# A change to a kernel

A Trainium2 kernel in raw Bass. Each change is traced through the code before it is run; then its result is given, and at the end why.

## The inputs

From the reference program:

~~~python
kernel_name = 'mk_adj_resnorm_d2_adj_r2_e32a69'
~~~

The reference program's inputs, by name, type and shape:

~~~text
x: float32 [4096, 256]
adj: bool [4096, 4096]
L0_gnn_masked_x: float32 [4096, 256]
L0_gnn_Wlq: float32 [256, 256]
L0_gnn_Wlk: float32 [256, 256]
L0_gnn_Wlv: float32 [256, 256]
L0_gnn_blv: float32 [256]
L0_gnn_Wgq: float32 [256, 256]
L0_gnn_Wgk: float32 [256, 256]
L0_gnn_Wgv: float32 [256, 256]
L0_gnn_bgv: float32 [256]
L0_gnn_Wes: float32 [256, 1]
L0_gnn_Wev: float32 [256, 256]
L0_gnn_bev: float32 [256]
L1_gnn_Wq: float32 [256, 256]
L1_gnn_Wk: float32 [256, 256]
L1_gnn_Wv: float32 [256, 256]
~~~

## The kernel

This version passes the check below. Parts that the changes do not touch are left out, as marked.

~~~python
from contextlib import ExitStack
import concourse.bass as bass
from concourse import mybir
F32 = mybir.dt.float32
F32R = mybir.dt.float32r
BF16 = mybir.dt.bfloat16
U8 = mybir.dt.uint8
U16 = mybir.dt.uint16
ALU = mybir.AluOpType
ACT = mybir.ActivationFunctionType
AX = mybir.AxisListType
P = 128
N = 4096
D = 256
H = D // P
TILES = N // P
PAIRS = TILES // 2
CHUNK = 1024
CHUNKS = N // CHUNK
BANK = 512
GROUP = 4
GROUPS = TILES // GROUP
RING = 3
SLAB = 4
SCALE = float(D) ** -0.5
EPS = 1e-5
MASKED = (-1e9, -1e30)
# ... lines 28 to 45 stand in the diff
    with eng.Fori(1 - layer, count) as i:
        body(i)
def wait_used(eng, sem, value):
    if not isinstance(value, int) or value > 0:
        eng.wait_ge(sem, value)
def steps(eng, layer, step):
    first = Tile(layer, 0, 0)
    step(None, first, first.after(1))
    def body(pair):
        for par in range(2):
            cur = Tile(layer, pair, par)
# ... lines 57 to 64 stand in the diff
            return ctx.enter_context(nc.semaphore(name))
        size = {F32: 4, F32R: 4, BF16: 2, U8: 1, U16: 2}
        top = [-(-nc.sbuf_base // 32) * 32]
        def place(name, shape, dt, at=None):
            nbytes = size[dt]
            for d in shape[1:]:
                nbytes *= d
            where = top if at is None else at
            t = nc.alloc_sbuf_tensor_at(name, shape, dt, offset=where[0])
            where[0] += -(-nbytes // 32) * 32
            return t
        keys_hi = place("keys_hi", [P, H, N], F32R)
        keys_lo = place("keys_lo", [P, H, N], F32R)
        values_at = list(top)
        values = place("values", [P, TILES, 2 * D], F32R)
        probs_at = list(top)
        probs = place("probs", [P, 2, N], F32)
        ring_at = list(top)
        pt_hi = place("pt_hi", [P, RING, BANK], F32R)
# ... lines 84 to 91 stand in the diff
        edge_v = place("edge_v", [P, 2, D], F32)
# ... lines 93 to 95 left out
        w_ev = place("w_ev", [P, 2, H, D], F32R)
        w_q = place("w_q", [P, 2, H, D], F32R)
        ident = place("ident", [P, P], F32)
        u_bc = place("u_bc", [P, D], F32)
        wes_bc = place("wes_bc", [P, D], F32)
        gv_bc = place("gv_bc", [P, D], F32)
        bev_bc = place("bev_bc", [P, D], F32)
# ... lines 103 to 112 left out
        rstd = place("rstd", [P, 1], F32)
# ... lines 114 to 129 stand in the diff
        x_bar = place("x_bar", [P, H, P], F32, ring_at)
        gk = place("gk", [P, H, P], F32, ring_at)
        x_total = place("x_total", [P, H], F32, ring_at)
        ones_f = place("ones_f", [P, P], F32, ring_at)
        raw = {w: place(f"raw_{w}", [P, H, D], F32, values_at)
# ... lines 135 to 139 left out
        ps_scores = [psum(f"ps_scores{i}", CHUNK) for i in range(2)]
# ... lines 141 to 157 stand in the diff
        stored = [sem(f"stored{i}") for i in range(2)]
        const_set = sem("const_set")
        ident_set = sem("ident_set")
# ... lines 161 to 178 stand in the diff
        rt_mm = sem("rt_mm")
        rt_hi = sem("rt_hi")
        rt_lo = sem("rt_lo")
        q_mm = sem("q_mm")
        q_hi = sem("q_hi")
        q_lo = sem("q_lo")
        edge_mm = sem("edge_mm")
        edge_set = sem("edge_set")
        global_dot = sem("global_dot")
        edge_dot = sem("edge_dot")
        scores_mm = sem("scores_mm")
        mask_set = sem("mask_set")
# ... lines 191 to 193 left out
        pt_mm = sem("pt_mm")
# ... lines 195 to 199 left out
        epi_step = sem("epi_step")
# ... lines 201 to 207 stand in the diff
        @block.sync
# ... lines 209 to 243 stand in the diff
                    sp.dma_start(rows_max[:, t.par], masked_x[bass.ds(t.n * P, P), :]).then_inc(s, 16)
                    sp.dma_start(rows_res[:, t.par], x[bass.ds(t.n * P, P), :]).then_inc(s, 16)
                else:
                    sp.dma_start(rows_max[:, t.par], x1_pairs[bass.ds(t.pair * P, P), t.par * D:(t.par + 1) * D]
                                 ).then_inc(s, 16)
            def load_adj(t):
                sp.dma_start(adj8[:, t.par * N:(t.par + 1) * N], a["adj"][bass.ds(t.n * P, P), :]
                             ).then_inc(adj_in[t.par], 16)
            def load_adj_t(t, c):
# ... lines 253 to 294 stand in the diff
            pool.wait_ge(const_set, 1)
            nc.gpsimd.affine_select(out=ident[:], in_=ident[:], compare_op=ALU.not_equal, fill=1.0, base=0,
                                    pattern=[[-1, P]], channel_multiplier=1).then_inc(ident_set, 1)
            nc.gpsimd.memset(ones_f[:], 1.0).then_inc(ones_set, 1)
            nc.gpsimd.memset(f32(ones[:]), 1.0).then_inc(ones_set, 1)
# ... lines 300 to 302 left out
            def norm(t):
# ... lines 304 to 311 left out
                pool.wait_ge(normed, t.n + 1)
                if t.layer == 0:
                    to = x1[bass.ds(t.n * P, P), :]
                else:
                    to = out_pairs[bass.ds(t.pair * P, P), t.par * D:(t.par + 1) * D]
                nc.gpsimd.dma_start(to, out_rows[:, t.par]).then_inc(stored[t.par], 16)
            def step(cur, nxt, far):
# ... lines 319 to 331 stand in the diff
        @block.tensor
        def _(pe):
            def split_mm(dst, lhs, rhs, start=True, stop=True):
                terms = [(h, i, j) for h in range(H) for i, j in ((0, 0), (0, 1), (1, 0))]
                for n, (h, i, j) in enumerate(terms):
                    last = nc.tensor.matmul(dst, lhs(i, h), rhs(j, h), start=start and n == 0,
                                            stop=stop and n == len(terms) - 1)
                return last
            def transpose_w(dst, w):
                for h in range(H):
                    for k in range(H):
                        last = nc.tensor.transpose(dst[:, h * D + k * P:h * D + k * P + P],
# ... lines 344 to 352 stand in the diff
                for k in range(H):
                    last = nc.tensor.matmul(ps_scores[0][:, h * D:(h + 1) * D], raw["Wq"][:, k, h * P:(h + 1) * P],
                                            raw["Wk"][:, k, :], start=k == 0, stop=k == H - 1)
            last.then_inc(setup_mm, 1)
            pe.wait_ge(setup_lo, 2)
            for h in range(H):
                for k in range(H):
                    last = nc.tensor.matmul(ps_scores[1][:, h * D:(h + 1) * D], wlq_t[:, k, h * P:(h + 1) * P],
                                            wlk_t[:, k, :], start=k == 0, stop=k == H - 1)
# ... lines 362 to 417 stand in the diff
                last.then_inc(scores_mm, 1)
            def prob_transposes(t, g):
                if g % 2 == 0:
                    pe.wait_ge(exped, t.n * CHUNKS + (g // 2 + 1))
                for b in range(GROUP):
                    col = (g * GROUP + b) * P
                    last = nc.tensor.transpose(ps_t[g % 2][:, b * P:(b + 1) * P], probs[:, t.par, col:col + P],
                                               ident[:])
                last.then_inc(pt_mm, 1)
            def values_product(t, g):
                for b in range(GROUP):
# ... lines 429 to 431 left out
                    last = nc.tensor.matmul(ps_out[:, 0:D], pt_lo[:, g % RING, sl], values[:, j, 0:D],
                                            start=False, stop=j == TILES - 1, skip_group_check=True)
# ... lines 434 to 457 stand in the diff
                        pe.wait_ge(pt_lo_set, cur.n * GROUPS + (g + 1))
                        if g + 2 < GROUPS:
                            prob_transposes(cur, g + 2)
# ... lines 461 to 473 stand in the diff
                            last = nc.tensor.matmul(ps_proj[:, h * P:(h + 1) * P], wgk[:, k, h * P:(h + 1) * P],
                                                    x_bar[:, k], start=k == 0, stop=k == H - 1)
                    last.then_inc(global_mm, 1)
                    for k in range(H):
                        last = nc.tensor.matmul(ps_out[:, 0:D], x_bar[:, k], wgv[:, k], start=k == 0, stop=k == H - 1)
                    last.then_inc(global_mm, 1)
                    pe.wait_ge(global_set, 1)
                    for k in range(H):
# ... lines 482 to 498 stand in the diff
            act.wait_ge(setup_mm, 3)
            hi(wgq_t[:], ps_out[:]).then_inc(setup_hi, 1)
            act.wait_ge(setup_mm, 4)
            hi(w_v1[:, 0], ps_proj[:]).then_inc(setup_hi, 1)
            act.wait_ge(setup_mm, 5)
# ... lines 504 to 524 stand in the diff
                        act.wait_ge(adj_in[t.par], t.layer_loads())
# ... lines 526 to 529 left out
                nc.scalar.activation(mask[:, c], src, ACT.Copy, scale=-MASKED[t.layer], bias=MASKED[t.layer]
                                     ).then_inc(mask_set, 1)
            def next_mask(t, c):
                act.wait_ge(masked, t.n * CHUNKS + (c + 1 - CHUNKS))
                mask_chunk(t, c)
            def exp_chunk(t, c):
# ... lines 536 to 541 left out
                chunk = probs[:, t.par, c * CHUNK:(c + 1) * CHUNK]
# ... lines 543 to 553 stand in the diff
                    wait_used(act, out_read, t.n)
                else:
# ... lines 556 to 582 stand in the diff
                    exp_chunk(nxt, 1)
# ... lines 584 to 599 stand in the diff
            def lo(dst, src, hi_half):
                return nc.vector.tensor_tensor(dst, src, f32(hi_half), ALU.subtract)
            dve.wait_ge(setup_mm, 1)
            nc.vector.tensor_copy(wlq_t[:], ps_t[0][:]).then_inc(setup_lo, 1)
            dve.wait_ge(setup_mm, 2)
            nc.vector.tensor_copy(wlk_t[:], ps_t[1][:]).then_inc(setup_lo, 1)
            dve.wait_ge(setup_hi, 3)
            lo(w_v[:, 1], raw["Wlv"][:], w_v[:, 0]).then_inc(setup_lo, 1)
            lo(w_ev[:, 1], raw["Wev"][:], w_ev[:, 0]).then_inc(setup_lo, 1)
            lo(blv_lo[:], blv[:], blv_hi[:]).then_inc(setup_lo, 1)
            dve.wait_ge(setup_hi, 5)
            lo(w_v1[:, 1], ps_proj[:], w_v1[:, 0]).then_inc(setup_lo, 1)
            dve.wait_ge(setup_hi, 6)
            lo(w_q1[:, 1], ps_scores[0][:, 0:BANK], w_q1[:, 0]).then_inc(setup_lo, 1)
# ... lines 614 to 641 stand in the diff
                                            ).then_inc(mean_step, 1)
                dve.wait_ge(global_mm, 1)
                nc.vector.tensor_copy(gk[:], ps_proj[:, 0:D]).then_inc(global_set, 1)
                dve.wait_ge(biases_in, 16 * 5)
                dve.wait_ge(global_mm, 2)
                nc.vector.tensor_tensor(gv_bc[:], ps_out[:, 0:D], gv_bc[:], ALU.add).then_inc(global_set, 1)
                dve.wait_ge(global_mm, 3)
# ... lines 649 to 655 stand in the diff
                                                   scalar=0.0, op0=ALU.mult, op1=ALU.add,
# ... lines 657 to 673 stand in the diff
                                               in1=mask[:, c], scale=1.0, scalar=-3e38, op0=ALU.add, op1=ALU.max,
                                               accum_out=row_max[:, t.par, c:c + 1]).then_inc(masked, 1)
            def set_max(t):
                dve.wait_ge(masked, t.n * CHUNKS + CHUNKS)
                wait_used(dve, exped, t.n * CHUNKS - CHUNKS)
                nc.vector.tensor_reduce(neg_max[:, t.par:t.par + 1], row_max[:, t.par, 0:6 if t.layer == 0 else 5],
                                        AX.X, ALU.max, negate=True).then_inc(max_set, 1)
# ... lines 681 to 683 left out
            def epilogue(t):
# ... lines 685 to 726 left out
                dve.drain()
# ... lines 728 to 742 stand in the diff
                if nxt is not None:
                    mask_scores(nxt, 3)
# ... lines 745 to 761 stand in the diff
                    dve.wait_ge(w1_out, 32)
                else:
# ... lines 764 to 771 stand in the diff
        'L1_gnn_Wk', 'L1_gnn_Wv']
# ... lines 773 to 788 left out
~~~

## The check

Each version is built for the chip and then run in the instruction-level simulator with its race detector on. The run must end, and the outputs must be finite and agree with the reference within bounds. A version can fail by a data race, a semaphore race, a deadlock, NaN or inf, wrong values, a read of memory that it has not written, or a refusal by the build. The simulator fills memory that was never written with NaN and refuses most reads of bytes that still belong to an earlier tile. The race detector takes semaphore waits and drains, with what follows from them, as order. Queue order serves between TensorE's matmuls and transposes, except in the row-tile case below; on another engine it does not order a compute instruction's write after an earlier compute instruction's read, whatever the distance. It also counts as data races, when nothing orders them, two engines on one PSUM bank and 32-partition quadrant, reads included; two matmuls from different row tiles of one tiling mode into one bank and quadrant; and two Pool instructions in which different Q7 cores both read or both write the same 16 partitions, the cores being counted from each operand's start partition. A wait on an engine's compute instruction covers its earlier compute instructions. Most reads of SBUF or PSUM bytes last written under another tensor's name are refused, padding included.

## Change 1, to the kernel above

~~~diff
--- before.py
+++ after.py
@@ -28,18 +28,28 @@
 FLOOR = -1e29
 TINY = 1e-30
 EPI_STEPS = (7, 3)
-BODY = 2 * SLAB
+UNIT = 2
+UNITS = TILES // UNIT
+BODY = 2 * SLAB // UNIT
 class Tile:
     def __init__(self, layer, pair, par):
         self.layer, self.pair, self.par = layer, pair, par
         self.n = pair * 2 + (TILES * layer + par)
+        self.m = pair + PAIRS * layer
     def after(self, k):
         q = self.par + k
         return Tile(self.layer, self.pair + q // 2, q % 2)
     def loads(self, dmas=1):
-        return (self.pair + (PAIRS * self.layer + 1)) * (16 * dmas)
+        return (self.m + 1) * (16 * dmas)
     def layer_loads(self, dmas=1):
         return (self.pair + 1) * (16 * dmas)
+class Unit:
+    def __init__(self, layer, i, b):
+        self.layer, self.i, self.b, self.slot = layer, i, b, b % 2
+        self.u = i * BODY + b
+        self.n = i * BODY + (UNITS * layer + b)
+    def after(self):
+        return Unit(self.layer, self.i + (self.b + 1) // BODY, (self.b + 1) % BODY)
 def loop(eng, layer, count, body):
     if layer == 0:
         body(0)
@@ -57,8 +67,18 @@
             step(cur, cur.after(1), cur.after(2))
     loop(eng, layer, PAIRS - 1, body)
     cur = Tile(layer, PAIRS - 1, 0)
-    step(cur, cur.after(1), None)
+    step(cur, cur.after(1), Tile(1, 0, 0) if layer == 0 else None)
     step(cur.after(1), None, None)
+def units(eng, layer, step):
+    step(Unit(layer, 0, 0), None)
+    def body(i):
+        for b in range(BODY):
+            u = Unit(layer, i, b)
+            step(u.after(), u)
+    loop(eng, layer, UNITS // BODY - 1, body)
+    for b in range(BODY):
+        u = Unit(layer, UNITS // BODY - 1, b)
+        step(u.after() if b < BODY - 1 else None, u)
 def adj_resnorm(nc, a, out):
     with ExitStack() as ctx:
         def sem(name):
@@ -84,8 +104,8 @@
         pt_lo = place("pt_lo", [P, RING, BANK], F32R)
         adj8 = place("adj8", [P, 2 * N], U8)
         mask = place("mask", [P, CHUNKS, CHUNK], BF16)
-        q_split = place("q_split", [P, 2, 2, H, P], F32R)
-        r_split = place("r_split", [P, 2, 2, H, P], F32R)
+        q_split = place("q_split", [P, 2, H, 2 * P], F32R)
+        r_split = place("r_split", [P, 2, H, 2 * P], F32R)
         rows_q = place("rows_q", [P, 2, D], F32)
         rows_max = place("rows_max", [P, 2, D], F32)
         rows_res = place("rows_res", [P, 2, D], F32)
@@ -114,16 +134,15 @@
         minus_half = place("minus_half", [P, 1], F32)
         eps = place("eps", [P, 1], F32)
         w_v = place("w_v", [P, 2, H, D], F32R, probs_at)
+        slab = place("slab", [P, 2, SLAB, D], F32, probs_at)
+        x_hi = place("x_hi", [P, 2, H, UNIT * P], F32R, probs_at)
+        x_lo = place("x_lo", [P, 2, H, UNIT * P], F32R, probs_at)
         w_v1 = place("w_v1", [P, 2, H, D], F32R, probs_at)
         w_q1 = place("w_q1", [P, 2, H, D], F32R, probs_at)
-        slab = place("slab", [P, 2, SLAB, D], F32, probs_at)
-        x_hi = place("x_hi", [P, 2, H, P], F32R, probs_at)
-        x_lo = place("x_lo", [P, 2, H, P], F32R, probs_at)
         blv = place("blv", [1, D], F32, probs_at)
         blv_hi = place("blv_hi", [1, D], F32R, probs_at)
         blv_lo = place("blv_lo", [1, D], F32R, probs_at)
         ones = place("ones", [1, P], F32R, probs_at)
-        x_sums = place("x_sums", [P, TILES, H], F32, probs_at)
         wgk = place("wgk", [P, H, D], F32, ring_at)
         wgv = place("wgv", [P, H, D], F32, ring_at)
         wgq_t = place("wgq_t", [P, H, D], F32, ring_at)
@@ -141,17 +160,18 @@
         ps_t = [psum(f"ps_t{i}", BANK) for i in range(2)]
         ps_out = psum("ps_out", BANK)
         ps_proj = psum("ps_proj", BANK)
-        ps_value = [ps_scores[0][:, 0:D], ps_scores[1][:, 0:D]]
+        ps_value = [ps_scores[s][:, 0:BANK] for s in range(2)]
+        ps_sum = [ps_out[:, 0:1], ps_scores[0][:, BANK:BANK + 1]]
         x1 = nc.dram_tensor("x1_rows", (N, D), F32).ap()
         w1_kept = nc.dram_tensor("w1_kept", (2, P, 2 * H * D), F32).ap()
         x1_pairs = x1.rearrange("(n two) d -> n (two d)", two=2)
         out_pairs = out.rearrange("(n two) d -> n (two d)", two=2)
         adj16 = a["adj"].bitcast(U16)
         masked_x, x = a["L0_gnn_masked_x"], a["x"]
-        weights_in = sem("weights_in")
+        weights_in = [sem(f"weights_in{i}") for i in range(2)]
         biases_in = sem("biases_in")
         slab_in = [sem(f"slab_in{i}") for i in range(2)]
-        rows_q_in = [sem(f"rows_q_in{i}") for i in range(2)]
+        rows_q_in = sem("rows_q_in")
         rows_res_in = [[sem(f"rows_res_in{l}{i}") for i in range(2)] for l in range(2)]
         adj_in = [sem(f"adj_in{i}") for i in range(2)]
         adj_t_in = [sem(f"adj_t_in{c}") for c in range(CHUNKS)]
@@ -161,18 +181,21 @@
         ones_set = sem("ones_set")
         floor_set = sem("floor_set")
         w1_out = sem("w1_out")
-        w1_in = sem("w1_in")
+        w_v1_in = sem("w_v1_in")
+        w_q1_in = sem("w_q1_in")
         setup_mm = sem("setup_mm")
         setup_hi = sem("setup_hi")
         setup_lo = sem("setup_lo")
         xt_mm = sem("xt_mm")
         xt_hi = sem("xt_hi")
         xt_lo = sem("xt_lo")
-        xt_kept = sem("xt_kept")
+        keys_hi_set = sem("keys_hi_set")
+        keys_lo_set = sem("keys_lo_set")
         value_mm = sem("value_mm")
         value_hi = sem("value_hi")
         value_lo = sem("value_lo")
         x_summed = sem("x_summed")
+        sums_read = sem("sums_read")
         mean_step = sem("mean_step")
         global_mm = sem("global_mm")
         global_set = sem("global_set")
@@ -201,7 +224,6 @@
         stats_set = sem("stats_set")
         var_step = sem("var_step")
         normed = sem("normed")
-        values_flat = values[:].rearrange("p t d -> p (t d)")
         def f32(t):
             return t.bitcast(F32)
         block = ctx.enter_context(nc.Block())
@@ -209,35 +231,28 @@
         def _(sp):
             def w_rows(w):
                 return w.rearrange("(h p) d -> p h d", p=P)
-            for w in ("Wlq", "Wlk", "Wgq", "Wlv", "Wev"):
-                sp.dma_start(raw[w][:], w_rows(a["L0_gnn_" + w])).then_inc(weights_in, 16)
-            for w in ("Wq", "Wk", "Wv"):
-                sp.dma_start(raw[w][:], w_rows(a["L1_gnn_" + w])).then_inc(weights_in, 16)
-            sp.dma_start(blv[:], a["L0_gnn_blv"].rearrange("(o d) -> o d", o=1)).then_inc(weights_in, 16)
+            for w in ("Wlq", "Wlk"):
+                sp.dma_start(raw[w][:], w_rows(a["L0_gnn_" + w])).then_inc(weights_in[0], 16)
+            for w in ("Wgq", "Wlv", "Wev"):
+                sp.dma_start(raw[w][:], w_rows(a["L0_gnn_" + w])).then_inc(weights_in[1], 16)
+            for w in ("Wv", "Wq", "Wk"):
+                sp.dma_start(raw[w][:], w_rows(a["L1_gnn_" + w])).then_inc(weights_in[1], 16)
+            sp.dma_start(blv[:], a["L0_gnn_blv"].rearrange("(o d) -> o d", o=1)).then_inc(weights_in[1], 16)
             def load_slabs(layer, rows, end, start=0):
                 view = rows.rearrange("(g s p) d -> g p s d", s=SLAB, p=P)
                 for g in range(start, end):
                     if g >= 2:
-                        sp.wait_ge(xt_mm, TILES * layer + SLAB * (g - 1))
+                        sp.wait_ge(xt_mm, UNITS * layer + SLAB // UNIT * (g - 1))
+                    if layer == 1:
+                        for par in range(2):
+                            sp.wait_ge(stored[par], 16 * (SLAB // 2) * (g + 1))
                     sp.dma_start(slab[:, g % 2], view[g]).then_inc(slab_in[g % 2], 16)
-            flat = "p k h d -> p (k h d)"
-            load_slabs(0, x, 2)
-            sp.wait_ge(setup_lo, 7)
-            sp.dma_start(w1_kept[0], f32(w_v1[:]).rearrange(flat)).then_inc(w1_out, 16)
-            sp.dma_start(w1_kept[1], f32(w_q1[:]).rearrange(flat)).then_inc(w1_out, 16)
-            load_slabs(0, x, TILES // SLAB, 2)
-            sp.dma_start(wgk[:], w_rows(a["L0_gnn_Wgk"])).then_inc(biases_in, 16)
-            sp.dma_start(wgv[:], w_rows(a["L0_gnn_Wgv"])).then_inc(biases_in, 16)
-            for t, name in ((gv_bc, "bgv"), (bev_bc, "bev")):
-                row = a["L0_gnn_" + name].rearrange("(o d) -> o d", o=1)
-                sp.dma_start(t[:], row.to_broadcast([P, D])).then_inc(biases_in, 16)
-            sp.dma_start(wes_bc[:], a["L0_gnn_Wes"].rearrange("d o -> o d").to_broadcast([P, D])).then_inc(biases_in, 16)
             def load_rows_q(t):
                 if t.layer == 0:
-                    sp.dma_start(rows_q[:, t.par], masked_x[bass.ds(t.n * P, P), :]).then_inc(rows_q_in[t.par], 16)
+                    rows = masked_x[bass.ds(t.pair * (2 * P), 2 * P), :].rearrange("(t p) d -> p t d", p=P)
                 else:
-                    sp.dma_start(rows_q[:, t.par], x1_pairs[bass.ds(t.pair * P, P), t.par * D:(t.par + 1) * D]
-                                 ).then_inc(rows_q_in[t.par], 16)
+                    rows = x1_pairs[bass.ds(t.pair * P, P), :].rearrange("p (t d) -> p t d", d=D)
+                sp.dma_start(rows_q[:], rows).then_inc(rows_q_in, 16)
             def load_rows_res(t):
                 s = rows_res_in[t.layer][t.par]
                 if t.layer == 0:
@@ -253,42 +268,55 @@
                 sp.dma_start_transpose(adj8.bitcast(U16)[:, c * CHUNK:(c + 1) * CHUNK],
                                        adj16[c * CHUNK:(c + 1) * CHUNK, bass.ds(t.pair * P, P)]
                                        ).then_inc(adj_t_in[c], 16)
-            for layer in range(2):
-                first = Tile(layer, 0, 0)
-                if layer == 1:
-                    sp.wait_ge(mask_set, CHUNKS * TILES)
-                    for c in range(CHUNKS):
-                        load_adj_t(first, c)
-                    for par in range(2):
-                        sp.wait_ge(stored[par], 16 * PAIRS)
+            def step(cur, nxt, far):
+                if far is not None:
+                    if far.layer == 0:
+                        if cur is not None:
+                            sp.wait_ge(mask_set, far.n * CHUNKS - CHUNKS)
+                        load_adj(far)
+                    elif far.par == 0:
+                        sp.wait_ge(mask_set, far.n * CHUNKS)
+                        for c in range(CHUNKS):
+                            load_adj_t(far, c)
+                    if far.par == 0:
+                        sp.wait_ge(rt_mm, far.m)
+                        if cur.layer == 0:
+                            sp.wait_ge(global_dot, far.n)
+                            sp.wait_ge(edge_dot, far.n)
+                        if far.layer != cur.layer:
+                            for par in range(2):
+                                sp.wait_ge(stored[par], 16)
+                        load_rows_q(far)
+                if nxt is not None and cur is not None:
+                    wait_used(sp, normed, nxt.n - 1)
+                    load_rows_res(nxt)
+                if far is not None and cur is not None and far.layer != cur.layer:
                     sp.wait_ge(w1_out, 32)
-                    sp.dma_start(f32(w_v[:]).rearrange(flat), w1_kept[0]).then_inc(w1_in, 16)
-                    sp.dma_start(f32(w_q[:]).rearrange(flat), w1_kept[1]).then_inc(w1_in, 16)
-                    load_slabs(1, x1, TILES // SLAB)
-                load_rows_q(first)
-                load_rows_res(first)
-                if layer == 0:
-                    load_adj(first)
-                def step(cur, nxt, far):
-                    if far is not None:
-                        if layer == 0:
-                            if cur is not None:
-                                sp.wait_ge(mask_set, far.n * CHUNKS - CHUNKS)
-                            load_adj(far)
-                        elif far.par == 0:
-                            sp.wait_ge(mask_set, far.n * CHUNKS)
-                            for c in range(CHUNKS):
-                                load_adj_t(far, c)
-                        if cur is not None or layer == 1:
-                            sp.wait_ge(rt_mm, far.n - 1)
-                        if cur is not None and layer == 0:
-                            sp.wait_ge(global_dot, far.n - 1)
-                            sp.wait_ge(edge_dot, far.n - 1)
-                        load_rows_q(far)
-                    if nxt is not None and cur is not None:
-                        wait_used(sp, normed, nxt.n - 1)
-                        load_rows_res(nxt)
-                steps(sp, layer, step)
+                    sp.wait_ge(q_mm, PAIRS)
+                    sp.dma_start(f32(w_q[:]).rearrange(flat), w1_kept[1]).then_inc(w_q1_in, 16)
+            flat = "p k h d -> p (k h d)"
+            first = Tile(0, 0, 0)
+            load_rows_q(first)
+            load_slabs(0, x, 2)
+            sp.wait_ge(setup_lo, 7)
+            sp.dma_start(w1_kept[0], f32(w_v1[:]).rearrange(flat)).then_inc(w1_out, 16)
+            sp.dma_start(w1_kept[1], f32(w_q1[:]).rearrange(flat)).then_inc(w1_out, 16)
+            load_slabs(0, x, TILES // SLAB, 2)
+            sp.dma_start(wgk[:], w_rows(a["L0_gnn_Wgk"])).then_inc(biases_in, 16)
+            sp.dma_start(wgv[:], w_rows(a["L0_gnn_Wgv"])).then_inc(biases_in, 16)
+            for t, name in ((gv_bc, "bgv"), (bev_bc, "bev")):
+                row = a["L0_gnn_" + name].rearrange("(o d) -> o d", o=1)
+                sp.dma_start(t[:], row.to_broadcast([P, D])).then_inc(biases_in, 16)
+            sp.dma_start(wes_bc[:], a["L0_gnn_Wes"].rearrange("d o -> o d").to_broadcast([P, D])).then_inc(biases_in, 16)
+            load_rows_res(first)
+            load_adj(first)
+            steps(sp, 0, step)
+            first = Tile(1, 0, 0)
+            sp.wait_ge(pt_mm, (TILES - 1) * GROUPS)
+            sp.dma_start(f32(w_v[:]).rearrange(flat), w1_kept[0]).then_inc(w_v1_in, 16)
+            load_slabs(1, x1, TILES // SLAB)
+            load_rows_res(first)
+            steps(sp, 1, step)
         @block.gpsimd
         def _(pool):
             nc.gpsimd.memset(ident[:], 0.0).then_inc(const_set, 1)
@@ -319,13 +347,12 @@
                 if cur is not None:
                     norm(cur)
             for layer in range(2):
-                def body(i):
-                    for b in range(BODY):
-                        j, s = i * BODY + b, b % 2
-                        pool.wait_ge(xt_lo, j + (TILES * layer + 1))
-                        nc.gpsimd.tensor_copy(keys_hi[:, :, bass.ds(j * P, P)], f32(x_hi[:, s])).then_inc(xt_kept, 1)
-                        nc.gpsimd.tensor_copy(keys_lo[:, :, bass.ds(j * P, P)], f32(x_lo[:, s])).then_inc(xt_kept, 1)
-                loop(pool, layer, TILES // BODY, body)
+                def keep_lo(t, v):
+                    if t is not None:
+                        pool.wait_ge(xt_lo, t.n + 1)
+                        nc.gpsimd.tensor_copy(keys_lo[:, :, bass.ds(t.u * (UNIT * P), UNIT * P)], f32(x_lo[:, t.slot])
+                                              ).then_inc(keys_lo_set, 1)
+                units(pool, layer, keep_lo)
                 steps(pool, layer, step)
             for par in range(2):
                 pool.wait_ge(stored[par], 2 * 16 * PAIRS)
@@ -344,9 +371,10 @@
                                                    w[:, k, h * P:(h + 1) * P], ident[:])
                 return last
             pe.wait_ge(ident_set, 1)
-            pe.wait_ge(weights_in, 16 * 9)
+            pe.wait_ge(weights_in[0], 16 * 2)
             transpose_w(ps_t[0], raw["Wlq"]).then_inc(setup_mm, 1)
             transpose_w(ps_t[1], raw["Wlk"]).then_inc(setup_mm, 1)
+            pe.wait_ge(weights_in[1], 16 * 7)
             transpose_w(ps_out, raw["Wgq"]).then_inc(setup_mm, 1)
             transpose_w(ps_proj, raw["Wv"]).then_inc(setup_mm, 1)
             for h in range(H):
@@ -362,56 +390,74 @@
             last.then_inc(setup_mm, 1)
             pe.wait_ge(setup_lo, 8)
             pe.wait_ge(ones_set, 2)
-            def key_transposes(layer, i, b):
-                if b % SLAB == 0:
-                    pe.wait_ge(slab_in[b // SLAB], (i + (TILES // SLAB // 2 * layer + 1)) * 16)
+            def key_transposes(t):
+                s, first_tile = t.b * UNIT // SLAB, t.b * UNIT % SLAB
+                if first_tile == 0:
+                    pe.wait_ge(slab_in[s], (t.i + (TILES // SLAB // 2 * t.layer + 1)) * 16)
                 for h in range(H):
-                    last = nc.tensor.transpose(ps_t[b % 2][:, h * P:(h + 1) * P],
-                                               slab[:, b // SLAB, b % SLAB, h * P:(h + 1) * P], ident[:])
+                    for b in range(UNIT):
+                        rows = slab[:, s, first_tile + b, h * P:(h + 1) * P]
+                        last = nc.tensor.transpose(ps_t[t.slot][:, (h * UNIT + b) * P:(h * UNIT + b + 1) * P], rows,
+                                                   ident[:])
                 last.then_inc(xt_mm, 1)
-            def value_product(layer, i, b):
-                s = b % 2
-                wait_used(pe, value_lo, i * BODY + (TILES * layer + max(b - 1, 0)))
-                last = split_mm(ps_value[s], lambda k, h: (x_hi, x_lo)[k][:, s, h],
-                                lambda k, h: w_v[:, k, h], stop=layer == 1)
-                if layer == 0:
-                    nc.tensor.matmul(ps_value[s], ones[:], blv_hi[:], start=False, stop=False)
-                    last = nc.tensor.matmul(ps_value[s], ones[:], blv_lo[:], start=False, stop=True)
+            def row_sums(t):
+                s, first_tile = t.b * UNIT // SLAB, t.b * UNIT % SLAB
+                begins = isinstance(t.u, int) and t.u == 0
+                ends = isinstance(t.u, int) and t.u == UNITS - 1
+                for b in range(UNIT):
+                    for h in range(H):
+                        last = nc.tensor.matmul(ps_sum[h], slab[:, s, first_tile + b, h * P:(h + 1) * P], ones_f[:, 0:1],
+                                                start=begins and b == 0, stop=ends and b == UNIT - 1,
+                                                skip_group_check=True)
+                last.then_inc(x_summed, 1)
+            def value_product(v):
+                s = v.slot
+                pe.wait_ge(xt_lo, v.n + 1)
+                if v.layer or not isinstance(v.u, int) or v.u >= 2:
+                    pe.wait_ge(value_lo, v.n - 1)
+                for b in range(UNIT):
+                    dst = ps_value[s][:, b * D:(b + 1) * D]
+                    last = split_mm(dst, lambda k, h: (x_hi, x_lo)[k][:, s, h, b * P:(b + 1) * P],
+                                    lambda k, h: w_v[:, k, h], stop=v.layer == 1)
+                    if v.layer == 0:
+                        nc.tensor.matmul(dst, ones[:], blv_hi[:], start=False, stop=False)
+                        last = nc.tensor.matmul(dst, ones[:], blv_lo[:], start=False, stop=True)
                 last.then_inc(value_mm, 1)
-            def key_value_tiles(layer):
-                if layer:
-                    pe.wait_ge(w1_in, 32)
-                def body(i):
-                    for b in range(BODY + 1):
-                        if b < BODY:
-                            key_transposes(layer, i, b)
-                        if b >= 1:
-                            pe.wait_ge(xt_lo, i * BODY + (TILES * layer + b))
-                            value_product(layer, i, b - 1)
-                loop(pe, layer, TILES // BODY, body)
+            def key_value_unit(t, v):
+                if t is not None:
+                    key_transposes(t)
+                    if t.layer == 0:
+                        row_sums(t)
+                if v is not None:
+                    value_product(v)
             def query_transposes(t):
-                pe.wait_ge(rows_q_in[t.par], t.loads())
+                pe.wait_ge(rows_q_in, t.loads())
                 for h in range(H):
-                    last = nc.tensor.transpose(ps_proj[:, D + h * P:D + (h + 1) * P],
-                                               rows_q[:, t.par, h * P:(h + 1) * P], ident[:])
+                    for par in range(2):
+                        last = nc.tensor.transpose(ps_proj[:, (2 * h + par) * P:(2 * h + par + 1) * P],
+                                                   rows_q[:, par, h * P:(h + 1) * P], ident[:])
                 last.then_inc(rt_mm, 1)
             def query_product(t):
-                pe.wait_ge(rt_lo, t.n + 1)
+                pe.wait_ge(rt_lo, t.m + 1)
                 for half in range(H):
-                    last = split_mm(ps_proj[:, half * P:(half + 1) * P],
+                    last = split_mm(ps_proj[:, half * 2 * P:(half + 1) * 2 * P],
                                     lambda k, h: w_q[:, k, h, half * P:(half + 1) * P],
-                                    lambda k, h: r_split[:, t.par, k, h])
+                                    lambda k, h: r_split[:, k, h])
                 last.then_inc(q_mm, 1)
             def edge_values(t):
-                split_mm(ps_proj[:, 0:D], lambda k, h: r_split[:, t.par, k, h],
-                         lambda k, h: w_ev[:, k, h]).then_inc(edge_mm, 1)
+                pe.wait_ge(q_lo, t.m + 1)
+                for par in range(2):
+                    last = split_mm(ps_proj[:, par * D:(par + 1) * D],
+                                    lambda k, h: r_split[:, k, h, par * P:(par + 1) * P],
+                                    lambda k, h: w_ev[:, k, h])
+                last.then_inc(edge_mm, 1)
             def scores(t, c):
                 dst = ps_scores[c % 2]
                 for h in range(H):
                     for k, keys in ((0, keys_hi), (0, keys_lo), (1, keys_hi)):
                         for b in range(CHUNK // BANK):
                             col = c * CHUNK + b * BANK
-                            last = nc.tensor.matmul(dst[:, b * BANK:(b + 1) * BANK], q_split[:, t.par, k, h],
+                            last = nc.tensor.matmul(dst[:, b * BANK:(b + 1) * BANK], q_split[:, k, h, t.par * P:(t.par + 1) * P],
                                                     keys[:, h, col:col + BANK],
                                                     start=h == 0 and k == 0 and keys is keys_hi,
                                                     stop=h == H - 1 and k == 1, skip_group_check=True)
@@ -434,24 +480,22 @@
                 last.then_inc(pv_mm, 1)
             def step(cur, nxt, far):
                 for c in range(CHUNKS):
-                    if c == 3 and cur is not None:
-                        prob_transposes(cur, 0)
-                        prob_transposes(cur, 1)
+                    if c == 3:
+                        if far is not None and far.par == 0:
+                            pe.wait_ge(q_lo, far.m)
+                            if cur.layer == 0:
+                                pe.wait_ge(edge_set, far.n)
+                            query_transposes(far)
+                        if cur is not None:
+                            prob_transposes(cur, 0)
+                            prob_transposes(cur, 1)
                     if nxt is not None:
                         if c == 0:
-                            pe.wait_ge(q_lo, nxt.n + 1)
+                            pe.wait_ge(q_lo, nxt.m + 1)
                         if cur is not None or c >= 2 or nxt.layer:
                             pe.wait_ge(masked, nxt.n * CHUNKS + (c - 1))
                         scores(nxt, c)
-                    if far is not None and c == 0:
-                        pe.wait_ge(q_lo, far.n)
-                        if far.layer == 0 and cur is not None:
-                            pe.wait_ge(edge_set, cur.n + 1)
-                        query_transposes(far)
-                    if far is not None and c == 1:
-                        query_product(far)
                 if cur is None and nxt.layer == 0:
-                    pe.wait_ge(q_lo, far.n + 1)
                     edge_values(nxt)
                 if cur is not None:
                     for g in range(GROUPS):
@@ -461,13 +505,21 @@
                         if g == 0:
                             wait_used(pe, out_read, cur.n)
                         values_product(cur, g)
-                        if g == 3 and nxt is not None and nxt.layer == 0:
-                            pe.wait_ge(q_lo, (far or nxt).n + 1)
+                        if g == 1 and far is not None and far.par == 0:
+                            if far.layer != cur.layer:
+                                pe.wait_ge(w_q1_in, 16)
+                            query_product(far)
+                        if g == 3 and nxt is not None and nxt.par == 0 and nxt.layer == 0:
                             edge_values(nxt)
+            first = Tile(0, 0, 0)
+            query_transposes(first)
+            query_product(first)
             for layer in range(2):
-                key_value_tiles(layer)
+                if layer:
+                    pe.wait_ge(w_v1_in, 16)
+                units(pe, layer, key_value_unit)
                 if layer == 0:
-                    pe.wait_ge(mean_step, 3)
+                    pe.wait_ge(mean_step, H)
                     pe.wait_ge(biases_in, 16 * 5)
                     for h in range(H):
                         for k in range(H):
@@ -482,17 +534,15 @@
                         last = nc.tensor.matmul(ps_t[0][:, 0:D], gk[:, k], wgq_t[:, k], start=k == 0, stop=k == H - 1)
                     last.then_inc(global_mm, 1)
                     pe.wait_ge(global_set, 3)
-                first = Tile(layer, 0, 0)
-                query_transposes(first)
-                query_product(first)
-                pe.wait_ge(xt_kept, 2 * TILES * (layer + 1))
-                pe.wait_ge(value_lo, TILES * (layer + 1))
+                pe.wait_ge(keys_hi_set, UNITS * (layer + 1))
+                pe.wait_ge(keys_lo_set, UNITS * (layer + 1))
+                pe.wait_ge(value_lo, UNITS * (layer + 1))
                 steps(pe, layer, step)
         @block.scalar
         def _(act):
             def hi(dst, src, **kw):
                 return nc.scalar.activation(dst, src, ACT.Copy, **kw)
-            act.wait_ge(weights_in, 16 * 9)
+            act.wait_ge(weights_in[1], 16 * 7)
             hi(w_v[:, 0], raw["Wlv"][:]).then_inc(setup_hi, 1)
             hi(w_ev[:, 0], raw["Wev"][:]).then_inc(setup_hi, 1)
             hi(blv_hi[:], blv[:]).then_inc(setup_hi, 1)
@@ -504,21 +554,19 @@
             hi(w_q1[:, 0], ps_scores[0][:, 0:BANK]).then_inc(setup_hi, 1)
             act.wait_ge(setup_mm, 6)
             hi(w_q[:, 0], ps_scores[1][:, 0:BANK], scale=SCALE).then_inc(setup_hi, 1)
-            def key_values(layer):
-                def body(i):
-                    for b in range(BODY + 1):
-                        n = i * BODY + (TILES * layer + b)
-                        if b < BODY:
-                            act.wait_ge(xt_mm, n + 1)
-                            used = i * BODY + (TILES * layer + max(b - 1, 0))
-                            wait_used(act, xt_kept, used * 2)
-                            wait_used(act, value_mm, used)
-                            hi(x_hi[:, b % 2], ps_t[b % 2][:, 0:D]).then_inc(xt_hi, 1)
-                        if b >= 1:
-                            act.wait_ge(value_mm, n)
-                            hi(values_flat[:, bass.ds((i * BODY + (b - 1)) * (2 * D), D)], ps_value[(b - 1) % 2]
-                               ).then_inc(value_hi, 1)
-                loop(act, layer, TILES // BODY, body)
+            def unit_values(v, k):
+                return values[:, bass.ds(v.u * UNIT, UNIT), k * D:(k + 1) * D]
+            def key_value_unit(t, v):
+                if t is not None:
+                    act.wait_ge(xt_mm, t.n + 1)
+                    if t.layer or not isinstance(t.u, int) or t.u >= 2:
+                        act.wait_ge(value_mm, t.n - 1)
+                    hi(x_hi[:, t.slot], ps_t[t.slot][:]).then_inc(xt_hi, 1)
+                    act.wait_ge(xt_hi, t.n + 1)
+                    hi(keys_hi[:, :, bass.ds(t.u * (UNIT * P), UNIT * P)], f32(x_hi[:, t.slot])).then_inc(keys_hi_set, 1)
+                if v is not None:
+                    act.wait_ge(value_mm, v.n + 1)
+                    hi(unit_values(v, 0), ps_value[v.slot]).then_inc(value_hi, 1)
             def mask_chunk(t, c):
                 if t.layer == 0:
                     if c == 0:
@@ -543,11 +591,11 @@
                 nc.scalar.activation(chunk, chunk, ACT.Exp, bias=neg_max[:, t.par:t.par + 1],
                                      accum_out=sums[:, t.par, c:c + 1]).then_inc(exped, 1)
             def query_rows_hi(t):
-                act.wait_ge(rt_mm, t.n + 1)
-                hi(r_split[:, t.par, 0], ps_proj[:, D:2 * D]).then_inc(rt_hi, 1)
+                act.wait_ge(rt_mm, t.m + 1)
+                hi(r_split[:, 0], ps_proj[:]).then_inc(rt_hi, 1)
             def query_hi(t):
-                act.wait_ge(q_mm, t.n + 1)
-                hi(q_split[:, t.par, 0], ps_proj[:, 0:D]).then_inc(q_hi, 1)
+                act.wait_ge(q_mm, t.m + 1)
+                hi(q_split[:, 0], ps_proj[:]).then_inc(q_hi, 1)
             def prob_hi(t, g):
                 act.wait_ge(pt_mm, t.n * GROUPS + (g + 1))
                 if g < RING:
@@ -556,27 +604,31 @@
                     act.wait_ge(pv_mm, t.n * GROUPS + (g + 1 - RING))
                 hi(pt_hi[:, g % RING], ps_t[g % 2][:]).then_inc(pt_hi_set, 1)
             def step(cur, nxt, far):
+                queries = far is not None and far.par == 0
+                masks = far is not None and (cur is None or far.layer == cur.layer)
                 if cur is not None:
                     exp_chunk(cur, 2)
                     exp_chunk(cur, 3)
-                if far is not None:
+                if masks:
+                    next_mask(far, 0)
+                    next_mask(far, 1)
+                if queries:
                     query_rows_hi(far)
-                    next_mask(far, 0)
-                    query_hi(far)
-                    next_mask(far, 1)
                 if cur is not None:
                     prob_hi(cur, 0)
                     prob_hi(cur, 1)
-                if far is not None:
+                if masks:
                     next_mask(far, 2)
                 if cur is not None:
                     prob_hi(cur, 2)
-                if far is not None:
+                if masks:
                     next_mask(far, 3)
                 if cur is not None:
                     prob_hi(cur, 3)
                 if nxt is not None:
                     exp_chunk(nxt, 0)
+                if queries:
+                    query_hi(far)
                 if cur is not None:
                     prob_hi(cur, 4)
                 if nxt is not None:
@@ -584,16 +636,17 @@
                 if cur is not None:
                     for g in range(5, GROUPS):
                         prob_hi(cur, g)
+                if cur is not None and nxt is None and cur.layer == 0:
+                    for c in range(CHUNKS):
+                        next_mask(Tile(1, 0, 0), c)
+            first = Tile(0, 0, 0)
+            query_rows_hi(first)
+            query_hi(first)
             for layer in range(2):
-                key_values(layer)
-                first = Tile(layer, 0, 0)
-                for c in range(CHUNKS):
-                    if layer:
-                        next_mask(first, c)
-                    else:
+                units(act, layer, key_value_unit)
+                if layer == 0:
+                    for c in range(CHUNKS):
                         mask_chunk(first, c)
-                query_rows_hi(first)
-                query_hi(first)
                 steps(act, layer, step)
         @block.vector
         def _(dve):
@@ -614,28 +667,22 @@
             dve.wait_ge(setup_hi, 7)
             nc.vector.scalar_tensor_tensor(out=w_q[:, 1], in0=ps_scores[1][:, 0:BANK], scalar=SCALE,
                                            in1=f32(w_q[:, 0]), op0=ALU.mult, op1=ALU.subtract).then_inc(setup_lo, 1)
-            def key_values(layer):
-                def body(i):
-                    for b in range(BODY + 1):
-                        n = i * BODY + (TILES * layer + b)
-                        if b < BODY:
-                            dve.wait_ge(xt_hi, n + 1)
-                            if layer == 0:
-                                nc.vector.tensor_reduce(x_sums[:, bass.ds(i * BODY + b, 1), :].rearrange("p o h -> p (o h)"),
-                                                        ps_t[b % 2][:, 0:D].rearrange("p (h j) -> p h j", h=H),
-                                                        AX.X, ALU.add).then_inc(x_summed, 1)
-                            lo(x_lo[:, b % 2], ps_t[b % 2][:, 0:D], x_hi[:, b % 2]).then_inc(xt_lo, 1)
-                        if b >= 1:
-                            dve.wait_ge(value_hi, n)
-                            at = (i * BODY + (b - 1)) * (2 * D)
-                            lo(values_flat[:, bass.ds(at + D, D)], ps_value[(b - 1) % 2],
-                               values_flat[:, bass.ds(at, D)]).then_inc(value_lo, 1)
-                loop(dve, layer, TILES // BODY, body)
+            def unit_values(v, k):
+                return values[:, bass.ds(v.u * UNIT, UNIT), k * D:(k + 1) * D]
+            def key_value_unit(t, v):
+                if t is not None:
+                    dve.wait_ge(xt_hi, t.n + 1)
+                    if t.layer or not isinstance(t.u, int) or t.u >= 2:
+                        dve.wait_ge(keys_lo_set, t.n - 1)
+                    lo(x_lo[:, t.slot], ps_t[t.slot][:], x_hi[:, t.slot]).then_inc(xt_lo, 1)
+                if v is not None:
+                    dve.wait_ge(value_hi, v.n + 1)
+                    lo(unit_values(v, 1), ps_value[v.slot], unit_values(v, 0)).then_inc(value_lo, 1)
             def global_terms():
-                dve.wait_ge(x_summed, TILES)
-                nc.vector.tensor_reduce(x_total[:], x_sums[:].rearrange("p j h -> p h j"), AX.X, ALU.add
-                                        ).then_inc(mean_step, 1)
-                dve.wait_ge(mean_step, 1)
+                dve.wait_ge(x_summed, UNITS)
+                for h in range(H):
+                    nc.vector.tensor_copy(x_total[:, h:h + 1], ps_sum[h]).then_inc(sums_read, 1)
+                dve.wait_ge(sums_read, H)
                 dve.wait_ge(ones_set, 1)
                 for h in range(H):
                     nc.vector.tensor_scalar(x_bar[:, h], ones_f[:], x_total[:, h:h + 1], 1.0 / N, ALU.mult, ALU.mult
@@ -649,7 +696,7 @@
                 nc.vector.tensor_scalar(u_bc[:], ps_t[0][:, 0:D], SCALE, None, ALU.mult).then_inc(global_set, 1)
                 dve.wait_ge(global_set, 3)
             def row_dots(t):
-                dve.wait_ge(rows_q_in[t.par], t.loads())
+                dve.wait_ge(rows_q_in, t.loads())
                 wait_used(dve, exped, t.n * CHUNKS + (1 - 2 * CHUNKS))
                 for k, vec, dot in ((0, u_bc, global_dot), (1, wes_bc, edge_dot)):
                     nc.vector.tensor_tensor_reduce(out=dot_out[:], in0=rows_q[:, t.par], in1=vec[:], scale=1.0,
@@ -657,17 +704,18 @@
                                                    accum_out=row_max[:, t.par, 4 + k:5 + k]).then_inc(dot, 1)
                     dve.wait_ge(dot, t.n + 1)
             def query_rows_lo(t):
-                dve.wait_ge(rt_hi, t.n + 1)
-                lo(r_split[:, t.par, 1], ps_proj[:, D:2 * D], r_split[:, t.par, 0]).then_inc(rt_lo, 1)
+                dve.wait_ge(rt_hi, t.m + 1)
+                lo(r_split[:, 1], ps_proj[:], r_split[:, 0]).then_inc(rt_lo, 1)
             def query_lo(t):
-                dve.wait_ge(q_hi, t.n + 1)
-                lo(q_split[:, t.par, 1], ps_proj[:, 0:D], q_split[:, t.par, 0]).then_inc(q_lo, 1)
+                dve.wait_ge(q_hi, t.m + 1)
+                lo(q_split[:, 1], ps_proj[:], q_split[:, 0]).then_inc(q_lo, 1)
             def edge_rows(t):
-                dve.wait_ge(edge_mm, t.n + 1)
-                nc.vector.tensor_tensor(edge_v[:, t.par], ps_proj[:, 0:D], bev_bc[:], ALU.add).then_inc(edge_set, 1)
+                dve.wait_ge(edge_mm, t.m + 1)
+                nc.vector.tensor_tensor(edge_v[:, t.par], ps_proj[:, t.par * D:(t.par + 1) * D], bev_bc[:], ALU.add
+                                        ).then_inc(edge_set, 1)
             def mask_scores(t, c):
                 count = dve.compute_val(t.n * CHUNKS + (c + 1))
-                dve.wait_ge(xt_kept, 2 * TILES * (t.layer + 1))
+                dve.wait_ge(keys_lo_set, UNITS * (t.layer + 1))
                 dve.wait_ge(mask_set, count)
                 dve.wait_ge(scores_mm, count)
                 nc.vector.tensor_tensor_reduce(out=probs[:, t.par, c * CHUNK:(c + 1) * CHUNK], in0=ps_scores[c % 2][:],
@@ -728,15 +776,14 @@
                 nc.vector.bn_aggr(mean_var[:, p], stats[:]).then_inc(stats_set, 1)
                 assert done[0] == EPI_STEPS[t.layer]
             def step(cur, nxt, far):
-                if far is not None:
-                    query_rows_lo(far)
+                queries = far is not None and far.par == 0
+                edges = nxt is not None and nxt.par == 0 and nxt.layer == 0
                 if nxt is not None:
                     mask_scores(nxt, 0)
                     mask_scores(nxt, 1)
-                if far is not None:
-                    query_lo(far)
-                if nxt is not None:
                     mask_scores(nxt, 2)
+                if queries:
+                    query_rows_lo(far)
                 if cur is not None:
                     prob_lo(cur, 0)
                     prob_lo(cur, 1)
@@ -745,17 +792,24 @@
                     set_max(nxt)
                 if far is not None and far.layer == 0:
                     row_dots(far)
-                if cur is None and nxt.layer == 0:
+                if cur is None and edges:
                     edge_rows(nxt)
+                    edge_rows(nxt.after(1))
                 if cur is not None:
                     for g in range(2, GROUPS):
                         prob_lo(cur, g)
-                        if g == 5 and nxt is not None and nxt.layer == 0:
+                        if g == 3 and queries:
+                            query_lo(far)
+                        if g == 5 and edges:
                             edge_rows(nxt)
                     epilogue(cur)
+                    if edges:
+                        edge_rows(nxt.after(1))
+            first = Tile(0, 0, 0)
+            query_rows_lo(first)
+            query_lo(first)
             for layer in range(2):
-                key_values(layer)
-                first = Tile(layer, 0, 0)
+                units(dve, layer, key_value_unit)
                 if layer == 0:
                     global_terms()
                     row_dots(first)
@@ -764,8 +818,6 @@
                     for par in range(2):
                         nc.vector.memset(row_max[:, par, 4:5], FLOOR).then_inc(floor_set, 1)
                     dve.wait_ge(floor_set, 2)
-                query_rows_lo(first)
-                query_lo(first)
                 steps(dve, layer, step)
 _INS = ['x', 'adj', 'L0_gnn_masked_x', 'L0_gnn_Wlq', 'L0_gnn_Wlk', 'L0_gnn_Wlv', 'L0_gnn_blv', 'L0_gnn_Wgq',
         'L0_gnn_Wgk', 'L0_gnn_Wgv', 'L0_gnn_bgv', 'L0_gnn_Wes', 'L0_gnn_Wev', 'L0_gnn_bev', 'L1_gnn_Wq',
~~~

### Trace

1. Hunks in order.
- Constants and classes: UNIT=2, UNITS=16, BODY=4; `Tile.m` counts pairs; `Unit` has slot, u and n.
- `steps` passes `Tile(1,0,0)` as far at the end of layer 0; new `units` driver.
- q_split and r_split become pair-wide; w_v, slab, x_hi and x_lo move to the front of probs_at; x_sums goes.
- ps_value becomes a whole bank; ps_sum is ps_out column 0 and ps_scores[0] column 512.
- Semaphores: weights_in split, rows_q_in single, w_v_in/w_q_in split, keys_hi_set, keys_lo_set and sums_read new, xt_kept gone.
- SP: load_rows_q per pair, slab waits in units, layer 1 prefetch.
- Pool: only keys_lo copies. ACT: keys_hi copies.
- PE: key_transposes on two tiles, new row_sums on slab, pair-wide queries and edges.
- DVE: the reduction into x_sums is replaced by copies from ps_sum; query and edge steps move.

2. Unit driver. Layer 0: t=0 first, then body(0) gives t=1..4, the Fori trips i=1,2 give t=5..12, and the tail i=3 gives t=13,14,15 and None. Each unit is visited once as t and once as v. `begins` holds only for integer u=0 and `ends` only for u=15, which both arrive as Python integers. The count of 16 for xt_mm, x_summed and value_mm per layer agrees with UNITS.

3. Does the new probs overlay fit? Bytes: w_v 4096, slab 8192 (to 12288), x_hi 4096 (16384), x_lo 4096 (20480), w_v1 4096, w_q1 4096 (28672), blv triple 3072 (31744), ones 512 (32256). probs has 2*4096*4 = 32768. It fits, with w_v, slab and x_hi exactly in probs[:, 0].

4. Layer 1 reload: `sp.wait_ge(pt_mm, (TILES - 1) * GROUPS)` is 248, so tiles 0..30 are transposed. Tile 30 is the last user of probs[:, 0], and pt_mm follows exped, which follows masked. Tile 31 uses probs[:, 1], where only x_lo lies among the tensors rewritten; x_lo is written after xt_hi, which follows xt_mm on PE, behind tile 31's transposes. Closed.

5. PSUM in the key phase. ps_value[s] is bank 0 of ps_scores[s]; the two b groups run one after the other, so the second start clears bits only after the first group is finished and leaves data alone, as the Trainium skill says of the PSUM bits. ps_sum[1] is the other bank of ps_scores[0], ps_sum[0] is in ps_out; neither shares a bank with an open group. The earlier ACT read of ps_out (wgq_t) is covered by `pe.wait_ge(setup_lo, 8)` through setup_hi 7. ones_f is covered by `pe.wait_ge(ones_set, 2)`.

6. ps_t and x slots. key_transposes(t) rewrites the slot of t-2; value_product(t-2) already waited for `xt_lo` t-1, which covers that unit's DVE read, and ACT's read through xt_hi. x_hi is rewritten after `act.wait_ge(value_mm, t.n - 1)`; ACT's own keys_hi copy of t-2 is covered by the wait for xt_hi made at unit t-1. x_lo is rewritten after keys_lo_set t-1 and, through xt_hi, value_mm t-1. ps_value rewrite waits value_lo v-1. All closed.

7. Slab slots. SP, layer 0: `load_slabs(0, x, 2)` fills slots 0 and 1. For g=2: `sp.wait_ge(xt_mm, UNITS * layer + SLAB // UNIT * (g - 1))`, so value 2, then the DMA writes slab[:, 0]. Units 0 and 1 cover tiles 0..3, so xt_mm=2 comes from the last transpose of unit 1.
Who reads slab[:, 0] after that? On PE, key_value_unit runs `key_transposes(t)` and then, for layer 0, `row_sums(t)`. The transposes end with `last.then_inc(xt_mm, 1)`; row_sums(1) then reads `slab[:, s, first_tile + b, h * P:(h + 1) * P]` with s=0, first_tile=2, b=0,1, h=0,1. These four matmuls stand after the increment.

8. Is anything else between those reads and the DMA? They increment x_summed. The only printed wait for x_summed is `dve.wait_ge(x_summed, UNITS)` in global_terms, value 16, after the key phase. SP's other waits before g=2 are setup_lo 7, which PE satisfies with setup work before any unit. value_mm, xt_lo and keys_lo_set are not waited for by SP here. A wait on xt_mm covers PE instructions up to the transpose, not the later row sums. So the write of slab 2 and row_sums(1) are unordered. The same holds at g=3 (wait 4, unit 3 reading slot 1) and at every later g up to 7 in layer 0. Layer 1 has no row_sums, so its wait is exact: g=2 needs 18, units 0 and 1.

9. Can timing hide it? The DMA has a latency of about 2 µs and four one-column matmuls are short, so the bytes may well be right. The detector takes only semaphore order, so the pair is still reported.

10. Remaining places. Queries: query_transposes(far) waits q_lo far.m and edge_set far.n, so ps_proj is free; first rows come from rows_q_in 16. rows_q reload waits rt_mm far.m plus both dots at far.n: complete. w_q is rewritten after `q_mm` 16 and PE waits `w_q1_in`. Layer 1's first row pair waits stored 16 on both parities, which are tiles 0 and 1. Slab g in layer 1 waits 32*(g+1) per parity, two tiles each. ACT's layer 1 masks follow tile 31, and adj8 is loaded after mask_set 128. No cycle is found: the first query runs after setup_lo 8 on PE, and ACT and DVE reach it right after their setup. The epilogue's reads of edge_v are left out, so nothing is claimed on them.

11. Weighing. Build operands look legal: an fp32 matmul with one output column, and ACT/DVE writes to PSUM do not appear. The one fault found is a read moved onto PE after the signal that frees its buffer, present on the first reuse of slab slot 0 and independent of schedule. It comes before any output. The forecast is a data race between SP's slab DMA and PE's row sums.

Verdict before the run: it fails with a data race (chance of passing: 5 in 100).

### Result

The version failed with a data race.

~~~text
RaceCondition: Single-core race (core 0)
WRITE(slab_87) without proper synchronization with prior op READ(slab_87) which is PE instruction #53, but this WRITE is only synchronized with PE instructions through #52. The current op is SDMA packets on HWDGE queue of SP (qSPDynamicHW) engines 0,1,2,3,4,5,6,7,8,9,10,11,12,13,14,15 (#14 on engine 0).
Prior Instruction I-707 :  PE Matmult out=[dt.float32@ps_out_set:[[512, 128], [1, 1]]] in=[dt.float32@ones_f_102_set:[[128, 128], [1, 1]], dt.float32@slab_87_set+512:[[2048, 128], [1, 128]]] start_tensor_calc=False stop_tensor_calc=False tile_size=(128, 128) tile_position=(0, 0) 
Current Instruction I-132 :  SP DMACopy wait:S[xt_mm]>=2 out=[dt.float32@slab_87_set:[[2048, 128], [256, 4], [1, 256]]] in=[dt.float32@in_x_dram_set+262144:[[256, 128], [32768, 4], [1, 256]]] queue=qSPDynamicHW mode=Copy oob_is_err=True cce_op=AluOpType.bypass single_packet=False ant_dge_precooked=True  update:S[slab_in0]+=16
~~~

## Trying a fix

Steps 7 and 8 found this. The READ, PE #53 (I-707, `ones_f` and `slab`+512), is a matmul of `row_sums`; the WRITE, SP I-132, waits only for `xt_mm`>=2, hence PE through #52. Layer 0 reloads must await `x_summed` too.

~~~diff
--- before.py
+++ after.py
@@ -244,4 +244,6 @@
                     if g >= 2:
                         sp.wait_ge(xt_mm, UNITS * layer + SLAB // UNIT * (g - 1))
+                        if layer == 0:
+                            sp.wait_ge(x_summed, SLAB // UNIT * (g - 1))
                     if layer == 1:
                         for par in range(2):
~~~

Each unit raises `x_summed` once, after its last slab read. For g=2 to 7 the counts 2 to 12 cover both units of the old slab, and those units need only slabs already issued, so no cycle arises. Layer 1 has no row sums and follows `pt_mm` 248. No space changes. The remaining risk is a second fault in the pair-wide queries, the overlay or the left-out epilogue; the printed waits there look complete. Chance of passing: 77 in 100.

The patched version passed the check.

The pass confirms that the missing order was between SP's slab reload and the row sums; the patched version was not run on a chip. The added wait cures the fault and gives up no part of the change: a layer 0 reload now waits for four more matmuls, exactly the readers it lacked. It also makes the `xt_mm` wait redundant in layer 0. Layer 1 needs no such wait. The forecast's remark on the left-out epilogue is a guess.

## Why change 1 failed

The rule is in the check's text: semaphore waits give order, and a wait on an engine's compute instruction covers it and its earlier compute instructions, not later ones. Before the change the sums came from `ps_t` on DVE, and PE's only printed slab reads were the transposes, which `xt_mm` covered.

On a chip the overlap is possible, since nothing holds the DMA back. The Trainium skill gives about 0.6 µs to first byte on this path, so the short matmuls likely finish first, but nothing guarantees it (not run).

The trace in hindsight. Steps 7 and 8 decided it and hold. Step 8's later slots, g=3 to 7, had the same fault, and the patched version covers them too.

One detail of step 8 is false: it says that PE satisfies `setup_lo` 7, but DVE's setup instructions raise that semaphore. They run before any unit, so the finding stands. Step 9 says that the detector takes only semaphore order; it also takes drains, and queue order between TensorE's matmuls and transposes, except in the row-tile case, but neither orders this DMA after the row sums.

Step 1 is false in two places. It names "w_v_in/w_q_in", but the code has `w_v1_in` and `w_q1_in`. It says "w_v, slab, x_hi and x_lo move to the front", but `w_v` was already first; the other three moved ahead of `w_v1`.

In step 2, the count of 16 per layer is true of `xt_mm` and `value_mm`, but of `x_summed` only in layer 0, since layer 1 runs no `row_sums`. Step 10 leaves `edge_v` open because the epilogue is left out. The patched version settles that doubt only for the simulator.

To carry over. When a change adds a second reader of a DMA-filled buffer, a compute instruction on another engine than the one that issues the refilling DMA, check that this DMA's waits cover that reader too: for example by an increment on the reader itself or on a later compute instruction or drain of its engine, or by a chain of waits that follows from one. An increment on an instruction that stands before the reader on the same engine does not cover it.
